# A change to a kernel

A Trainium2 kernel in Tile. Each change is traced through the code before it is run; then its result is given, and at the end why.

## The inputs

From the reference program:

~~~python
kernel_name = 'mk_adj_preln_d2_adj_512_d5d6c1'
def setup_inputs(seed: int = 0):
    np.random.seed(seed)
    _w = jnp.asarray
    def _rec_inputs():
        import jax
        import jax.numpy as jnp
        _gk = jax.random.key(seed)
        x = -0.0002928 + 1 * jax.random.normal(jax.random.fold_in(_gk, 1), (64, 256, 512), jnp.float32)
        _w = (1.0 + jnp.arange(256, dtype=jnp.float32)) ** -0.5
        _w = _w / _w.mean()
        _pij = jnp.clip(0.0625 * _w[:, None] * _w[None, :], 0.0, 1.0)
        _a = jax.random.uniform(jax.random.fold_in(_gk, 2), (256, 256)) < _pij
        _af = _a.astype(jnp.float32)
        adj = _af
        return x, adj
    x, adj = _rec_inputs()
    def _L0_gnn_setup():
        import jax, jax.numpy as jnp
        import numpy as np
        B, N, D, H = (4, 2048, 512, 8)
        HD = D // H
        key = jax.random.key(seed)
        ks = jax.random.split(key, 10)
        x = jax.random.normal(ks[0], (B, N, D), dtype=jnp.float32)
        adj = (jax.random.uniform(ks[1], (N, N)) < 0.1).astype(jnp.float32)
        s = 1.0 / np.sqrt(D)
        Wq = jax.random.normal(ks[2], (D, D), dtype=jnp.float32) * s
        Wk = jax.random.normal(ks[3], (D, D), dtype=jnp.float32) * s
        Wv = jax.random.normal(ks[4], (D, D), dtype=jnp.float32) * s
        Wo = jax.random.normal(ks[5], (D, D), dtype=jnp.float32) * s
        bq = jnp.zeros((D,), jnp.float32)
        bk = jnp.zeros((D,), jnp.float32)
        bv = jnp.zeros((D,), jnp.float32)
        bo = jnp.zeros((D,), jnp.float32)
        return {'x': x, 'adj': adj, 'Wq': Wq, 'bq': bq, 'Wk': Wk, 'bk': bk, 'Wv': Wv, 'bv': bv, 'Wo': Wo, 'bo': bo}
    _L0_gnn_all = _L0_gnn_setup()
    _L0_gnn_in = {k: v for k, v in _L0_gnn_all.items() if k in ('Wq', 'bq', 'Wk', 'bk', 'Wv', 'bv', 'Wo', 'bo', )}
    del _L0_gnn_all
    def _L1_gnn_setup():
        import jax, jax.numpy as jnp
        import numpy as np
        ALPHA = 0.2
        key = jax.random.key(seed)
        k0, k1, k2, k3 = jax.random.split(key, 4)
        B, N, C, F = (64, 1024, 512, 512)
        x = jax.random.normal(k0, (B, N, C), dtype=jnp.float32)
        W = jax.random.normal(k1, (C, F), dtype=jnp.float32) * (1.414 / np.sqrt(C + F))
        a = jax.random.normal(k2, (2 * F, 1), dtype=jnp.float32) * (1.414 / np.sqrt(2 * F + 1))
        beta = jnp.ones((1,), dtype=jnp.float32)
        mask = (jax.random.uniform(k3, (N, N)) < 0.3).astype(jnp.float32)
        return {'x': x, 'W': W, 'a': a, 'beta': beta, 'mask': mask}
    _L1_gnn_all = _L1_gnn_setup()
    _L1_gnn_in = {k: v for k, v in _L1_gnn_all.items() if k in ('W', 'a', 'beta', )}
    del _L1_gnn_all
    return {
        "x": x,
        "adj": adj,
        "L0_gnn_Wq": _L0_gnn_in["Wq"],
        "L0_gnn_bq": _L0_gnn_in["bq"],
        "L0_gnn_Wk": _L0_gnn_in["Wk"],
        "L0_gnn_bk": _L0_gnn_in["bk"],
        "L0_gnn_Wv": _L0_gnn_in["Wv"],
        "L0_gnn_bv": _L0_gnn_in["bv"],
        "L0_gnn_Wo": _L0_gnn_in["Wo"],
        "L0_gnn_bo": _L0_gnn_in["bo"],
        "L1_gnn_W": _L1_gnn_in["W"],
        "L1_gnn_a": _L1_gnn_in["a"],
        "L1_gnn_beta": _L1_gnn_in["beta"],
    }
~~~

## The kernel

This version passes the check below. Parts that the changes do not touch are left out, as marked.

~~~python
from contextlib import ExitStack
import concourse.bass as bass
import concourse.tile as tile
from concourse import mybir
from concourse.masks import make_identity
from concourse._compat import with_exitstack
F32 = mybir.dt.float32
I32 = mybir.dt.int32
AF = mybir.ActivationFunctionType
ALU = mybir.AluOpType
AX = mybir.AxisListType
ENG = mybir.EngineType
PSUM = bass.MemoryType.PSUM
P = 128
EPS = 1e-5
ALPHA = 0.2
SAFE = 1.0e30
@with_exitstack
def kernel_body(ctx: ExitStack, tc: tile.TileContext, x, adj, wq, bq, wk, bk, wv, bv, wo, bo, w, a, beta, out):
    nc = tc.nc
    B, N, D = x.shape
    H = 8
    HD = D // H
    HH = HD // 2
    NT = N // P
    DC = D // P
    QSCALE = 1.0 / 8.0
    NP = B // 2
    assert HD == 64 and N == 256 and D == 512 and B % 2 == 0
    const = ctx.enter_context(tc.tile_pool(name="const", bufs=1))
# ... lines 31 to 37 stand in the diff
        return pools["ps"].tile([P, 512], F32, tag="ps", name=name, bufs=8)
    def two(ps):
        return ps.rearrange("p (j n) -> p j n", j=2)
    main = ExitStack()
    pools["sb"] = main.enter_context(tc.tile_pool(name="sb", bufs=1))
    pools["ps"] = main.enter_context(tc.tile_pool(name="ps", bufs=1, space=PSUM))
    XT, A, QK, V, PT, PP, OT, XR, Y, H2, SC, ATT, ET = ({} for _ in range(13))
    def load(p):
        for g in (2 * p, 2 * p + 1):
            for t in range(NT):
                XT[g, t] = sb([P, D], "xt", f"x_{g}_{t}", 4)
                nc.sync.dma_start(XT[g, t], x[g, t * P:(t + 1) * P, :])
    load(0)
    ident = const.tile([P, P], F32, name="ident")
# ... lines 52 to 61 stand in the diff
        return src.rearrange("(q i s d) f -> q i d s f", q=2, i=4, s=2, d=HH)
    def weight(name, src, permuted=False):
        raw = const.tile([P, 3, 2, N], F32, name=f"{name}_b")
        b12 = blk("set", f"{name}_b12")
        tt = const.tile([P, 4, 2, N], F32, name=f"{name}_t")
        for dst, r, f in ((raw[:, 0], 0, 0), (raw[:, 1], 1, 0), (b12, 0, 1), (raw[:, 2], 1, 1)):
            if permuted:
                for i in range(4):
                    nc.sync.dma_start(dst[i * HH:(i + 1) * HH], wo_rows(src)[r, i, :, :, f * N:(f + 1) * N])
            else:
                nc.sync.dma_start(dst, rows_in_order(src)[r, :, :, f * N:(f + 1) * N])
        b11, b21, b22 = (raw[:, i] for i in range(3))
        t1, t2, t3, t4 = (tt[:, i] for i in range(4))
        nc.vector.tensor_tensor(t1, b12, b11, ALU.subtract)
# ... lines 76 to 84 left out
    WQ, _ = weight("wq", wq)
    WK, _ = weight("wk", wk)
    bq_sb = column("bq", bq)
    bk_sb = column("bk", bk)
    adj_sb = const.tile([P, NT, N], F32, name="adj_sb")
    nc.sync.dma_start(adj_sb, adj.rearrange("(t p) k -> p t k", p=P))
    WV, _ = weight("wv", wv)
    betai = const.tile([P, 3 * P], F32, name="betai")
    war = const.tile([P, 2, D], F32, name="war")
    maskT = const.tile([P, NT, N], F32, name="maskT")
    bo2 = const.tile([P, D], F32, name="bo2")
# ... lines 96 to 98 left out
        nc.scalar.activation(m, m, AF.Exp, scale=-1.0e9)
        ps = bank("maskt")
# ... lines 101 to 104 left out
    def along(ps, cols):
        for c, col in enumerate(cols):
            nc.tensor.transpose(ps[:, c * P:(c + 1) * P], col.to_broadcast([P, P]), ident)
    def project_b():
        WO, b12 = weight("wo", wo, True)
        nc.sync.dma_start(bo2, bo.partition_broadcast(P))
        bvc = sb([P, DC], "bvc", "bvc", 1)
        with nc.allow_non_contiguous_dma(reason="a bias, once"):
            bv_v = bv.rearrange("(q i s d) -> i d q s", q=2, i=4, s=2, d=HH)
            for i in range(4):
                for q in range(2):
# ... lines 116 to 128 stand in the diff
        bt = sb([P, 1], "bt", "beta", 1)
        nc.sync.dma_start(bt, beta.partition_broadcast(P))
        nc.gpsimd.memset(betai, 0.0)
        nc.vector.tensor_scalar(betai[:, P:2 * P], ident, bt, None, ALU.mult)
        wa = sb([P, 2, DC, 2], "wa", "wa", 1)
        for j in range(2):
            aj = sb([P, D], "xr", f"a_{j}", BUFS["xr"])
            nc.sync.dma_start(aj, a[j * D:(j + 1) * D, 0].partition_broadcast(P))
            for c in range(DC):
                for f in range(2):
                    b = ((WW[1], b12), (WW[2], WW[3]))[c // 2][f]
                    prod = sb([P, N], "rec", f"prod_{j}_{c}_{f}")
                    nc.vector.scalar_tensor_tensor(prod, b[:, c % 2, :], 1.0, aj[:, f * N:(f + 1) * N], op0=ALU.mult,
                                                   op1=ALU.mult, accum_out=wa[:, j, c, f:f + 1])
        nc.vector.tensor_tensor(wa[:, :, :, 0], wa[:, :, :, 0], wa[:, :, :, 1], ALU.add)
        for j in range(2):
            ps = bank(f"pwa_{j}")
# ... lines 146 to 215 stand in the diff
            for half in range(2):
                ps = pss[gi, half] = bank(f"tr_{g}_{half}")
                for c in range(2):
                    for t in range(NT):
                        f0 = (2 * half + c) * P
# ... lines 221 to 256 stand in the diff
                for c in range(2):
# ... lines 258 to 275 stand in the diff
                    nc.tensor.matmul(pss[2 * pair + h][:, k * N:(k + 1) * N], qk[hs, 1, k * P:(k + 1) * P],
                                     qk[hs, 0, :], start=True, stop=True)
        for i in range(4):
            pt = PT[b, q, i] = blk("pt", f"pt_{b}_{q}_{i}")
            nc.scalar.activation(pt, two(pss[i]), AF.Exp, scale=QSCALE)
# ... lines 281 to 288 stand in the diff
            for k in range(NT):
                for i in range(4):
                    c0 = i * HD + s * HH
                    nc.tensor.matmul(ps[i * HH:(i + 1) * HH, s * N:(s + 1) * N], v[:, k, c0:c0 + HH],
                                     pts[i][:, k, :], start=(k == 0), stop=(k == NT - 1))
        return ps
    def values(b, q):
        ps = weigh(V.pop((b, q)), [PT.pop((b, q, i)) for i in range(4)], f"{b}_{q}")
        sums = bank(f"sm_{b}_{q}")
        for i in range(4):
# ... lines 299 to 369 stand in the diff
        ET[g] = blk("eT", f"eT_{g}")
        ps = bank(f"at_{g}")
# ... lines 372 to 380 stand in the diff
            h2, eT = H2.pop(g), ET.pop(g)
            for half in range(2):
                ps = pss[gi, half] = bank(f"pz_{g}_{half}")
                for f in range(2):
                    fs = slice((2 * half + f) * P, (2 * half + f + 1) * P)
                    for k in range(NT):
                        nc.tensor.matmul(ps[:, f * N:(f + 1) * N], h2[:, k, fs], eT[:, k, :],
# ... lines 388 to 507 stand in the diff
    def general(src, dst, W, mask):
# ... lines 509 to 515 stand in the diff
        for t in range(NT):
            ps = bank(f"ftr_{t}")
            for c in range(DC):
                nc.tensor.transpose(ps[:, c * P:(c + 1) * P], xn[:, t, c * P:(c + 1) * P], ident)
            nc.scalar.activation(hT[:, :, t * P:(t + 1) * P], ps.rearrange("p (c q) -> p c q", c=DC), AF.Relu)
        qk = []
        for j, bias in enumerate((bq_sb, bk_sb)):
            qk.append(sb([P, DC, N], f"qk{j}", f"fqk{j}", 1))
            for d in range(DC):
                ps = bank(f"fqk_{j}_{d}")
# ... lines 526 to 528 left out
                nc.scalar.activation(qk[j][:, d, :], ps[:, :N], AF.Identity, bias=bias[:, d:d + 1])
# ... lines 530 to 536 left out
        for q in range(2):
            pts = []
            for i in range(4):
# ... lines 540 to 546 left out
                nmax = sb([P, NT], "nmax", f"fnmax_{q}_{i}", 2)
                ssum = sb([P, NT], "ssum", f"fssum_{q}_{i}", 2)
                nc.vector.tensor_reduce(nmax, s, AX.X, ALU.max, negate=True)
                for t in range(NT):
                    nc.scalar.activation(s[:, t, :], s[:, t, :], AF.Exp, bias=nmax[:, t:t + 1],
                                         accum_out=ssum[:, t:t + 1])
                nc.vector.reciprocal(ssum, ssum)
                nc.vector.tensor_tensor(s, s, ssum.unsqueeze(2).to_broadcast([P, NT, N]), ALU.mult)
                pts.append(sb([P, NT, N], "pt", f"fpt_{q}_{i}", 4))
                ps = bank(f"fat_{q}_{i}")
# ... lines 557 to 560 left out
                nc.vector.tensor_copy(pts[i], two(ps))
            ps = weigh(v[:, :, q * N:(q + 1) * N], pts, f"f{q}")
            nc.vector.tensor_copy(oT[:, 2 * q:2 * q + 2, :], two(ps))
        nc.gpsimd.tensor_tensor(xt, xt, bo2.unsqueeze(1).to_broadcast([P, NT, D]), ALU.add)
        for f in range(2):
            Y["f", f] = sb([P, NT, N], f"y{f}", f"fy{f}", 1)
            for t in range(NT):
                ps = bank(f"fo_{t}_{f}")
                for c in range(DC):
# ... lines 570 to 577 stand in the diff
        for f in range(DC):
            ps = bank(f"fz_{f}")
            for k in range(NT):
                nc.tensor.matmul(ps[:, :N], h2[:, k, f * P:(f + 1) * P], eT[:, k, :], start=(k == 0),
                                 stop=(k == NT - 1))
            nc.scalar.copy(zT[:, f, :], ps[:, :N])
        for t in range(NT):
# ... lines 585 to 600 stand in the diff
            pools["ps"] = st.enter_context(tc.tile_pool(name="fps", bufs=1, space=PSUM))
            W = []
            for j, src in enumerate((wq, wk, wv, wo, w)):
                t = sb([P, DC, D], f"w{j}", f"fw{j}", 1)
                if j == 3:
                    for i in range(4):
                        for q in range(2):
                            nc.sync.dma_start(t[i * HH:(i + 1) * HH, 2 * q:2 * q + 2, :], wo_rows(src)[q, i])
                else:
                    nc.sync.dma_start(t, src.rearrange("(c p) f -> p c f", p=P))
                W.append(t)
            mask = sb([P, NT, N], "mask", "fmask", 1)
            nc.vector.tensor_scalar(mask, adj_sb, -1.0, 1.0, ALU.mult, ALU.add)
            nc.vector.tensor_scalar(mask, mask, -1.0e9, None, ALU.mult)
# ... lines 615 to 620 left out
def kernel(**inputs):
# ... lines 622 to 627 left out
    arrays, args = {}, []
    for name in _INS:
        a = _np.ascontiguousarray(inputs[name])
        arrays[f"in_{name}_dram"] = a
        args.append(nc.dram_tensor(f"in_{name}_dram", a.shape, _mybir.dt.from_np(a.dtype), kind="ExternalInput").ap())
    for i, (shape, dtype) in enumerate(_OUTS):
        dt = _mybir.dt.from_np(_np.dtype(dtype))
        args.append(nc.dram_tensor(f"out_{i}_dram", shape, dt, kind="ExternalOutput").ap())
# ... lines 636 to 640 left out
~~~

## The check

Each version is built for the chip and then run in the instruction-level simulator with its race detector on. The run must end, and the outputs must be finite and agree with the reference within bounds. A version can fail by a data race, a semaphore race, a deadlock, NaN or inf, wrong values, a read of memory that it has not written, or a refusal by the build. The simulator fills memory that was never written with NaN and refuses most reads of bytes that still belong to an earlier tile. Tile gives a tile its slot at its first write; tiles of one tag take their slots in the order in which the code first writes them, while other ready work may be reordered; a deadlock over slots is found when the kernel is built. The race detector takes semaphore waits and drains, with what follows from them, as order. Queue order serves between TensorE's matmuls and transposes, except in the row-tile case below; on another engine it does not order a compute instruction's write after an earlier compute instruction's read, whatever the distance. It also counts as data races, when nothing orders them, two engines on one PSUM bank and 32-partition quadrant, reads included; two matmuls from different row tiles of one tiling mode into one bank and quadrant; and two Pool instructions in which different Q7 cores both read or both write the same 16 partitions, the cores being counted from each operand's start partition. A wait on an engine's compute instruction covers its earlier compute instructions. Most reads of SBUF or PSUM bytes last written under another tensor's name are refused, padding included.

## Change 1, to the kernel above

~~~diff
--- before.py
+++ after.py
@@ -31,7 +31,7 @@
     pools = {}
     def sb(shape, tag, name, bufs=2):
         return pools["sb"].tile(shape, F32, tag=tag, name=name, bufs=bufs)
-    BUFS = {"set": 13, "qk": 9, "v": 4, "pt": 4, "y": 4, "xr": 3, "e": 2, "eT": 2, "m": 2, "c": 2, "u": 4}
+    BUFS = {"set": 13, "qk": 8, "v": 4, "pt": 4, "y": 4, "xr": 4, "e": 2, "eT": 2, "m": 2, "c": 3, "u": 4}
     def blk(tag, name):
         return sb([P, 2, N], tag, name, BUFS[tag])
     def bank(name):
@@ -52,10 +52,11 @@
     make_identity(nc, ident)
     ones = const.tile([P, P], F32, name="ones")
     nc.gpsimd.memset(ones, 1.0)
-    mhalf = const.tile([P, NT], F32, name="mhalf")
+    mhalf = const.tile([P, 2 * NT], F32, name="mhalf")
     nc.gpsimd.memset(mhalf, -0.5)
-    acc = const.tile([P, 2, N], F32, name="acc")
+    acc = const.tile([P, N], F32, name="acc")
     nc.gpsimd.memset(acc, 0.0)
+    gsums = const.tile([P, B * NT], F32, name="gsums")
     def rows_in_order(src):
         return src.rearrange("(r c p) f -> r p c f", r=2, c=2)
     def wo_rows(src):
@@ -116,13 +117,13 @@
                     nc.sync.dma_start(bvc[i * HH:(i + 1) * HH, 2 * q:2 * q + 2], bv_v[i, :, q, :])
         ps = bank("pbo")
         for c in range(DC):
-            cb = sb([P, P], "dg", f"bvb_{c}")
+            cb = sb([P, P], "rec", f"bvb_{c}")
             nc.vector.tensor_scalar(cb, ones, bvc[:, c:c + 1], None, ALU.mult)
             for f in range(2):
                 b = ((WO[1], b12), (WO[2], WO[3]))[c // 2][f]
                 nc.tensor.matmul(ps[:, f * N:(f + 1) * N], cb, b[:, c % 2, :], start=(c == 0 and f == 0),
                                  stop=(c == DC - 1), skip_group_check=True)
-        nc.vector.tensor_tensor(bo2, bo2, ps, ALU.add)
+        nc.vector.scalar_tensor_tensor(bo2, bo2, -1.0, ps, op0=ALU.add, op1=ALU.add)
         return WO
     def project_a():
         WW, b12 = weight("w", w)
@@ -146,70 +147,70 @@
             along(ps, [wa[:, j, c, 0:1] for c in range(DC)])
             nc.vector.tensor_copy(war[:, j, :], ps)
         return WW
-    def moments(tiles, name):
-        st = sb([P, NT, 6], "st", f"st_{name}", 3)
-        mv = sb([P, NT, 2], "mv", f"mv_{name}", 3)
-        rstd = sb([P, NT], "rstd", f"rstd_{name}", 3)
-        nmr = sb([P, NT], "nmr", f"nmr_{name}", 3)
-        for t in range(NT):
-            if isinstance(tiles[t], tuple):
-                st2 = sb([P, 2, 6], "st2", f"st2_{name}_{t}", 4)
-                for f in range(2):
-                    nc.vector.bn_stats(st2[:, f, :], tiles[t][f])
-                nc.vector.bn_aggr(mv[:, t, :], st2)
-            else:
-                nc.vector.bn_stats(st[:, t, :], tiles[t])
-                nc.vector.bn_aggr(mv[:, t, :], st[:, t, :])
-        nc.vector.tensor_scalar(rstd, mv[:, :, 1], EPS, None, ALU.add)
-        nc.gpsimd.tensor_tensor(rstd, rstd, mhalf, ALU.pow)
-        nc.vector.scalar_tensor_tensor(nmr, mv[:, :, 0], -1.0, rstd, op0=ALU.mult, op1=ALU.mult)
-        return rstd, nmr
-    def unit(name, mm, put11, put12, put21, put22):
-        st = {}
-        def first():
-            st["a"] = bank(f"{name}_p1")
-            mm(1, st["a"], True)
-            st["u2"] = blk("u", f"{name}_u2")
-            nc.scalar.copy(st["u2"], two(st["a"]))
-        def fourth():
-            st["d"] = bank(f"{name}_p4")
-            mm(4, st["d"], True)
-        def second():
-            mm(2, st["a"], False)
-            put11(st["a"])
-        def sixth():
-            c = bank(f"{name}_p6")
-            mm(6, c, True)
-            nc.vector.tensor_tensor(st["u2"], two(c), st["u2"], ALU.add)
-        def seventh():
-            c = bank(f"{name}_p7")
-            mm(7, c, True)
-            st["u3"] = blk("u", f"{name}_u3")
-            nc.vector.tensor_tensor(st["u3"], two(c), st["u2"], ALU.add)
-        def fifth():
-            st["b"] = bank(f"{name}_p5")
-            mm(5, st["b"], True)
-            put22(st["b"], st["u3"])
-            put21(st["d"], st["u3"])
-        def third():
-            mm(3, st["b"], False)
-            put12(st["b"], st["u2"])
-        return [first, fourth, second, sixth, seventh, fifth, third]
-    def combine(s, a21=None, a22=None):
-        v, sub, add = nc.vector, ALU.subtract, ALU.add
-        for i, kind in ((7, "s3"), (5, "s1"), (6, "s2"), (3, "s4")):
-            s[i] = blk("set", f"{kind}_{s['name']}")
-        a21(s[7], sub, s[1])
-        a22(s[5], add, s["a21"])
-        v.tensor_tensor(s[6], s[5], s[1], sub)
-        v.tensor_tensor(s[3], s[2], s[6], sub)
-    def norm(p):
-        for g in (2 * p, 2 * p + 1):
-            rstd, nmr = moments([XT[g, t] for t in range(NT)], f"x{g}")
-            for t in range(NT):
-                nc.scalar.activation(XT[g, t], XT[g, t], AF.Identity, bias=nmr[:, t:t + 1], scale=rstd[:, t:t + 1])
-    def norm_t(p):
-        s = A["h", p] = {"name": f"h{p}"}
+    MV = {}
+    def stats(key, n, i, f, src):
+        if key not in MV:
+            MV[key] = (sb([P, n, 2, 6], f"st{n}", f"st_{key}"), sb([P, n, 2], f"mv{n}", f"mv_{key}"))
+        nc.vector.bn_stats(MV[key][0][:, i, f, :], src)
+    def scales(key, pieces):
+        st, mv = MV.pop(key)
+        n = mv.shape[1]
+        for i in range(n):
+            nc.vector.bn_aggr(mv[:, i, :], st[:, i, :pieces, :])
+        rstd = sb([P, n], f"rstd{n}", f"rstd_{key}")
+        mr = sb([P, n], f"mr{n}", f"mr_{key}")
+        nc.gpsimd.tensor_scalar(rstd, mv[:, :, 1], EPS, 1.0, ALU.add, ALU.mult)
+        nc.gpsimd.tensor_tensor(rstd, rstd, mhalf[:, :n], ALU.pow)
+        nc.gpsimd.tensor_tensor(mr, mv[:, :, 0], rstd, ALU.mult)
+        return rstd, mr
+    def minus(mr, key):
+        n = mr.shape[1]
+        nmr = sb([P, n], f"nmr{n}", f"nmr_{key}")
+        nc.scalar.mul(nmr, mr, -1.0)
+        return nmr
+    class Unit:
+        def __init__(self, name, mm):
+            self.name, self.mm = name, mm
+        def p(self, i):
+            if i in (2, 3):
+                self.mm(i, self.a if i == 2 else self.b, False)
+                return
+            ps = bank(f"{self.name}_p{i}")
+            setattr(self, {1: "a", 4: "d", 5: "b", 6: "k", 7: "k"}[i], ps)
+            self.mm(i, ps, True)
+            if i == 1:
+                self.u2 = blk("u", f"{self.name}_u2")
+                nc.scalar.copy(self.u2, two(ps))
+            if i == 6:
+                nc.vector.tensor_tensor(self.u2, two(ps), self.u2, ALU.add)
+            if i == 7:
+                self.u3 = blk("u", f"{self.name}_u3")
+                nc.vector.tensor_tensor(self.u3, two(ps), self.u2, ALU.add)
+    class Nothing:
+        def __getattr__(self, name):
+            return lambda *args: None
+    def blocks(key, name):
+        s = A[key] = {"name": name}
+        return s
+    def combine_31(s, a21, a22):
+        s[7] = blk("set", f"s3_{s['name']}")
+        a21(s[7], ALU.subtract, s[1])
+        s[5] = blk("set", f"s1_{s['name']}")
+        a22(s[5], ALU.add, s["a21"])
+    def combine_2(s):
+        s[6] = blk("set", f"s2_{s['name']}")
+        nc.vector.tensor_tensor(s[6], s[5], s[1], ALU.subtract)
+    def combine_4(s):
+        s[3] = blk("set", f"s4_{s['name']}")
+        nc.vector.tensor_tensor(s[3], s[2], s[6], ALU.subtract)
+    BLOCK = (1, 2, "a21", 4)
+    def x_stats(p, i):
+        stats(f"x{p}", 2 * NT, i, 0, XT[2 * p + i // NT, i % NT])
+    def x_normal(p, sc, i):
+        xt = XT[2 * p + i // NT, i % NT]
+        nc.scalar.activation(xt, xt, AF.Identity, bias=sc[1][:, i:i + 1], scale=sc[0][:, i:i + 1])
+    def x_t(p):
+        s = blocks(("h", p), f"h{p}")
         pss = {}
         for gi in range(2):
             g = 2 * p + gi
@@ -221,36 +222,41 @@
                         nc.tensor.transpose(ps[:, c * N + t * P:c * N + (t + 1) * P], XT[g, t][:, f0:f0 + P], ident)
                 dst = blk("set", f"h_{g}_{half}")
                 nc.scalar.activation(dst, two(ps), AF.Relu)
-                s[(1, 2, "a21", 4)[2 * gi + half]] = dst
+                s[BLOCK[2 * gi + half]] = dst
         def relu_of(ps):
             return lambda dst, op, other: nc.vector.scalar_tensor_tensor(dst, two(ps), 0.0, other, op0=ALU.max, op1=op)
-        combine(s, relu_of(pss[1, 0]), relu_of(pss[1, 1]))
+        combine_31(s, relu_of(pss[1, 0]), relu_of(pss[1, 1]))
         for g in (2 * p, 2 * p + 1):
             for t in range(NT):
                 XT.pop((g, t))
-    def unit_qk(p, ft):
-        s = A["h", p]
-        def mm(i, ps, start):
-            for j, wj in enumerate((WQ, WK)):
-                for c in range(2):
-                    nc.tensor.matmul(ps[:, j * N:(j + 1) * N], wj[i][:, c, ft * P:(ft + 1) * P], s[i][:, c, :],
-                                     start=(start and j == 0 and c == 0), stop=(c == 1), skip_group_check=True)
-        def new(gi, fh):
-            d = 2 * fh + ft
-            QK[2 * p + gi, d] = blk("qk", f"qk_{2 * p + gi}_{d}")
-            return QK[2 * p + gi, d], (bq_sb[:, d:d + 1], bk_sb[:, d:d + 1])
-        def put11(ps):
-            dst, bias = new(0, 0)
+    class UnitQK(Unit):
+        def __init__(self, p, ft):
+            s = A["h", p]
+            self.pair, self.ft = p, ft
+            def mm(i, ps, start):
+                for j, wj in enumerate((WQ, WK)):
+                    for c in range(2):
+                        nc.tensor.matmul(ps[:, j * N:(j + 1) * N], wj[i][:, c, ft * P:(ft + 1) * P], s[i][:, c, :],
+                                         start=(start and j == 0 and c == 0), stop=(c == 1), skip_group_check=True)
+            super().__init__(f"qk_{p}_{ft}", mm)
+        def new(self, gi, fh):
+            d = 2 * fh + self.ft
+            dst = QK[2 * self.pair + gi, d] = blk("qk", f"qk_{2 * self.pair + gi}_{d}")
+            return dst, (bq_sb[:, d:d + 1], bk_sb[:, d:d + 1])
+        def put11(self):
+            dst, bias = self.new(0, 0)
             for j in range(2):
-                nc.scalar.activation(dst[:, j, :], ps[:, j * N:(j + 1) * N], AF.Identity, bias=bias[j])
-        def put(gi, fh):
-            def do(ps, u):
-                dst, bias = new(gi, fh)
-                for j in range(2):
-                    nc.vector.scalar_tensor_tensor(dst[:, j, :], ps[:, j * N:(j + 1) * N], bias[j], u[:, j, :],
-                                                   op0=ALU.add, op1=ALU.add)
-            return do
-        return unit(f"qk_{p}_{ft}", mm, put11, put(0, 1), put(1, 0), put(1, 1))
+                nc.scalar.activation(dst[:, j, :], self.a[:, j * N:(j + 1) * N], AF.Identity, bias=bias[j])
+        def put(self, gi, fh, ps, u):
+            dst, bias = self.new(gi, fh)
+            for j in range(2):
+                nc.vector.scalar_tensor_tensor(dst[:, j, :], ps[:, j * N:(j + 1) * N], bias[j], u[:, j, :],
+                                               op0=ALU.add, op1=ALU.add)
+        def put2(self):
+            self.put(1, 1, self.b, self.u3)
+            self.put(1, 0, self.d, self.u3)
+        def put12(self):
+            self.put(0, 1, self.b, self.u2)
     def nodes_mm(s, wj):
         def mm(i, ps, start):
             for t in range(NT):
@@ -258,18 +264,24 @@
                     nc.tensor.matmul(ps[:, t * N:(t + 1) * N], s[i][:, c, t * P:(t + 1) * P], wj[i][:, c, :],
                                      start=(start and t == 0 and c == 0), stop=(c == 1), skip_group_check=True)
         return mm
-    def unit_v(p):
-        def new(gi, fh):
-            V[2 * p + gi, fh] = blk("v", f"v_{2 * p + gi}_{fh}")
-            return V[2 * p + gi, fh]
-        def put(gi, fh):
-            return lambda ps, u: nc.vector.tensor_tensor(new(gi, fh), two(ps), u, ALU.add)
-        return unit(f"v_{p}", nodes_mm(A["h", p], WV), lambda ps: nc.scalar.copy(new(0, 0), two(ps)),
-                    put(0, 1), put(1, 0), put(1, 1))
-    def scores(b, q):
+    class UnitV(Unit):
+        def __init__(self, p):
+            self.pair = p
+            super().__init__(f"v_{p}", nodes_mm(A["h", p], WV))
+        def new(self, gi, fh):
+            dst = V[2 * self.pair + gi, fh] = blk("v", f"v_{2 * self.pair + gi}_{fh}")
+            return dst
+        def put11(self):
+            nc.scalar.copy(self.new(0, 0), two(self.a))
+        def put2(self):
+            nc.vector.tensor_tensor(self.new(1, 1), two(self.b), self.u3, ALU.add)
+            nc.vector.tensor_tensor(self.new(1, 0), two(self.d), self.u3, ALU.add)
+        def put12(self):
+            nc.vector.tensor_tensor(self.new(0, 1), two(self.b), self.u2, ALU.add)
+    def scores(b, q, between=None):
         pss = [bank(f"sc_{b}_{q}_{i}") for i in range(4)]
         for pair in range(2):
-            qk = QK[b, 2 * q + pair]
+            qk = QK.pop((b, 2 * q + pair))
             for k in range(NT):
                 for h in range(2):
                     hs = slice(h * HD, (h + 1) * HD)
@@ -281,8 +293,8 @@
             nc.gpsimd.tensor_tensor(pt, pt, maskT, ALU.mult)
             pp = PP[b, q, i] = sb([P, N], "pp", f"pp_{b}_{q}_{i}", 4)
             nc.gpsimd.tensor_tensor(pp, pt[:, 0, :], pt[:, 1, :], ALU.add)
-        for pair in range(2):
-            QK.pop((b, 2 * q + pair))
+            if between and i in between:
+                between[i]()
     def weigh(v, pts, name):
         ps = bank(f"av_{name}")
         for s in range(2):
@@ -299,71 +311,80 @@
             nc.tensor.matmul(sums[i * HH:(i + 1) * HH, :N], ones[:, :HH], PP.pop((b, q, i)), start=True, stop=True)
         rec = sb([P, N], "rec", f"rec_{b}_{q}")
         nc.vector.reciprocal(rec, sums[:, :N])
-        nc.vector.tensor_tensor(acc[:, 0, :], sums[:, :N], acc[:, 0, :], ALU.add)
-        nc.gpsimd.tensor_tensor(acc[:, 1, :], acc[:, 1, :], rec, ALU.add)
+        nc.vector.tensor_tensor(acc, sums[:, :N], acc, ALU.add)
         OT[b, q] = blk("set", f"oT_{b}_{q}")
         nc.vector.tensor_tensor(OT[b, q], two(ps), rec.unsqueeze(1).to_broadcast([P, 2, N]), ALU.mult)
-    def combine_o(p):
-        s = A["o", p] = {"name": f"o{p}"}
-        for i, key in ((1, (0, 0)), (2, (0, 1)), ("a21", (1, 0)), (4, (1, 1))):
-            s[i] = OT.pop((2 * p + key[0], key[1]))
+        return lambda: nc.gpsimd.tensor_tensor(acc, acc, rec, ALU.add)
+    def o_blocks(p):
+        s = blocks(("o", p), f"o{p}")
+        for i, (gi, q) in zip(BLOCK, ((0, 0), (0, 1), (1, 0), (1, 1))):
+            s[i] = OT.pop((2 * p + gi, q))
         def of(src):
             return lambda dst, op, other: nc.gpsimd.tensor_tensor(dst, src, other, op)
-        combine(s, of(s["a21"]), of(s[4]))
+        combine_31(s, of(s["a21"]), of(s[4]))
     def residual(p, gi, fh):
         g = 2 * p + gi
         r = XR[g, fh] = blk("xr", f"xr_{g}_{fh}")
         nc.sync.dma_start(r, x[g].rearrange("(t p) c -> p t c", p=P)[:, :, fh * N:(fh + 1) * N])
         nc.gpsimd.tensor_tensor(r, r, bo2[:, fh * N:(fh + 1) * N].unsqueeze(1).to_broadcast([P, 2, N]), ALU.add)
-    def unit_o(p):
-        def new(gi, fh):
-            g = 2 * p + gi
-            Y[g, fh] = blk("y", f"y_{g}_{fh}")
-            return Y[g, fh], XR.pop((g, fh))
-        def put11(ps):
-            y, r = new(0, 0)
-            nc.vector.tensor_tensor(y, two(ps), r, ALU.add)
-        def put22(ps, u):
-            y, r = new(1, 1)
+    class UnitO(Unit):
+        def __init__(self, p):
+            self.pair = p
+            super().__init__(f"o_{p}", nodes_mm(A["o", p], WO))
+        def new(self, gi, fh):
+            g = 2 * self.pair + gi
+            y = Y[g, fh] = blk("y", f"y_{g}_{fh}")
+            return y, XR.pop((g, fh))
+        def put11(self):
+            y, r = self.new(0, 0)
+            nc.vector.tensor_tensor(y, two(self.a), r, ALU.add)
+        def put(self, gi, fh, ps, u):
+            y, r = self.new(gi, fh)
             nc.vector.tensor_tensor(y, two(ps), u, ALU.add)
             nc.vector.tensor_tensor(y, y, r, ALU.add)
-        def put(gi, fh):
-            def do(ps, u):
-                y, r = new(gi, fh)
-                nc.vector.tensor_tensor(two(ps), two(ps), u, ALU.add)
-                nc.vector.tensor_tensor(y, two(ps), r, ALU.add)
-            return do
-        return unit(f"o_{p}", nodes_mm(A.pop(("o", p)), WO), put11, put(0, 1), put(1, 0), put22)
-    def gat_nodes(g):
-        rstd, nmr = moments([(Y[g, 0][:, t, :], Y[g, 1][:, t, :]) for t in range(NT)], f"y{g}")
+        def put_in(self, gi, fh, ps, u):
+            y, r = self.new(gi, fh)
+            nc.vector.tensor_tensor(two(ps), two(ps), u, ALU.add)
+            nc.vector.tensor_tensor(y, two(ps), r, ALU.add)
+        def put2(self):
+            self.put(1, 1, self.b, self.u3)
+            self.put_in(1, 0, self.d, self.u3)
+        def put12(self):
+            self.put_in(0, 1, self.b, self.u2)
+    def y_stats(g, fh):
+        for t in range(NT):
+            stats(f"y{g}", NT, t, fh, Y[g, fh][:, t, :])
+    def normal(g, rstd, mr):
+        nmr = minus(mr, f"y{g}")
         h2 = H2[g] = sb([P, NT, D], "h2", f"h2_{g}")
-        sc = SC[g] = sb([P, NT, 2], "s12", f"s12_{g}", 3)
+        SC[g] = sb([P, NT, 2], "s12", f"s12_{g}", 3)
         for t in range(NT):
             for f in range(2):
                 nc.scalar.activation(h2[:, t, f * N:(f + 1) * N], Y[g, f][:, t, :], AF.Relu, bias=nmr[:, t:t + 1],
                                      scale=rstd[:, t:t + 1])
-            for j in range(2):
-                pr = sb([P, D], "m", f"pr_{g}_{t}_{j}", BUFS["m"])
-                nc.vector.scalar_tensor_tensor(pr, h2[:, t, :], 1.0, war[:, j, :], op0=ALU.mult, op1=ALU.mult,
-                                               accum_out=sc[:, t, j:j + 1])
+    def node_sums(g, t):
+        for j in range(2):
+            pr = sb([P, D], "c", f"pr_{g}_{t}_{j}", BUFS["c"])
+            nc.vector.scalar_tensor_tensor(pr, H2[g][:, t, :], 1.0, war[:, j, :], op0=ALU.mult, op1=ALU.mult,
+                                           accum_out=SC[g][:, t, j:j + 1])
     def gat_scores(g):
         sc = SC.pop(g)
         ps = bank(f"pe_{g}")
         along(ps, [sc[:, t, 1:2] for t in range(NT)])
         e = ATT[g] = blk("e", f"e_{g}")
         for t in range(NT):
-            nc.scalar.activation(e[:, t, :], ps[:, :N], AF.Identity, bias=sc[:, t, 0:1])
+            nc.vector.scalar_tensor_tensor(e[:, t, :], ps[:, :N], sc[:, t, 0:1], adj_sb[:, t, :], op0=ALU.add,
+                                           op1=ALU.mult)
         nc.vector.scalar_tensor_tensor(e, e, ALPHA, e, op0=ALU.mult, op1=ALU.max)
-        nc.vector.tensor_tensor(e, e, adj_sb, ALU.mult)
-        nmax = sb([P, NT], "gmax", f"gmax_{g}", 3)
-        ssum = sb([P, NT], "gsum", f"gsum_{g}", 3)
-        nc.vector.tensor_reduce(nmax, e, AX.X, ALU.max, negate=True)
-        for t in range(NT):
-            nc.scalar.activation(e[:, t, :], e[:, t, :], AF.Exp, bias=nmax[:, t:t + 1],
-                                 accum_out=ssum[:, t:t + 1])
-        nc.vector.reciprocal(ssum, ssum)
-        for t in range(NT):
-            nc.vector.scalar_tensor_tensor(e[:, t, :], e[:, t, :], ssum[:, t:t + 1],
+    def gat_exp(g):
+        for t in range(NT):
+            i = NT * g + t
+            nc.scalar.activation(ATT[g][:, t, :], ATT[g][:, t, :], AF.Exp, accum_out=gsums[:, i:i + 1])
+    def gat_divide(e, sums, name):
+        rec = sb([P, NT], "grec", f"grec_{name}", 3)
+        nc.vector.reciprocal(rec, sums)
+        for t in range(NT):
+            nc.vector.scalar_tensor_tensor(e[:, t, :], e[:, t, :], rec[:, t:t + 1],
                                            betai[:, (1 - t) * P:(3 - t) * P], op0=ALU.mult, op1=ALU.add)
     def gat_t(g):
         e = ATT.pop(g)
@@ -372,9 +393,9 @@
         for k in range(NT):
             for t in range(NT):
                 nc.tensor.transpose(ps[:, k * N + t * P:k * N + (t + 1) * P], e[:, t, k * P:(k + 1) * P], ident)
-        nc.vector.tensor_copy(ET[g], two(ps))
+        nc.scalar.copy(ET[g], two(ps))
     def gat_z(p):
-        s = A["z", p] = {"name": f"z{p}"}
+        s = blocks(("z", p), f"z{p}")
         pss = {}
         for gi in range(2):
             g = 2 * p + gi
@@ -388,120 +409,259 @@
                                          start=(k == 0), stop=(k == NT - 1))
                 dst = blk("set", f"z_{g}_{half}")
                 nc.scalar.copy(dst, two(ps))
-                s[(1, 2, "a21", 4)[2 * gi + half]] = dst
+                s[BLOCK[2 * gi + half]] = dst
         def of(ps):
             return lambda dst, op, other: nc.vector.tensor_tensor(dst, two(ps), other, op)
-        combine(s, of(pss[1, 0]), of(pss[1, 1]))
-    def unit_w(p):
-        def elu(src, gi, fh):
-            g = 2 * p + gi
+        combine_31(s, of(pss[1, 0]), of(pss[1, 1]))
+    class UnitW(Unit):
+        def __init__(self, p):
+            self.pair, self.o = p, {}
+            super().__init__(f"w_{p}", nodes_mm(A.pop(("z", p)), WW))
+        def elu(self, gi, fh, src, o=None):
+            g = 2 * self.pair + gi
             m = blk("m", f"m_{g}_{fh}")
             nc.scalar.activation(m, src, AF.Relu, scale=-1.0)
             nc.scalar.activation(m, m, AF.Exp, scale=-1.0)
-            nc.vector.scalar_tensor_tensor(m, m, -1.0, Y.pop((g, fh)), op0=ALU.add, op1=ALU.add)
-            o = blk("c", f"o_{g}_{fh}")
-            nc.vector.scalar_tensor_tensor(o, src, 0.0, m, op0=ALU.max, op1=ALU.add)
+            o = o or blk("c", f"o_{g}_{fh}")
+            nc.vector.scalar_tensor_tensor(o, src, 0.0, Y.pop((g, fh)), op0=ALU.max, op1=ALU.add)
+            self.o[gi, fh] = (o, m)
+        def finish(self, gi, fh, eng):
+            g = 2 * self.pair + gi
+            o, m = self.o[gi, fh]
+            eng.tensor_tensor(o, o, m, ALU.add)
             nc.sync.dma_start(out[g].rearrange("(t p) c -> p t c", p=P)[:, :, fh * N:(fh + 1) * N], o)
-        def put22(ps, u):
-            c = blk("c", f"c22_{p}")
-            nc.vector.tensor_tensor(c, two(ps), u, ALU.add)
-            elu(c, 1, 1)
-        def put(gi, fh):
-            def do(ps, u):
-                nc.vector.tensor_tensor(two(ps), two(ps), u, ALU.add)
-                elu(two(ps), gi, fh)
-            return do
-        return unit(f"w_{p}", nodes_mm(A.pop(("z", p)), WW), lambda ps: elu(two(ps), 0, 0), put(0, 1), put(1, 0),
-                    put22)
-    def run(steps):
-        for step in steps:
-            step()
+        def put11(self):
+            self.elu(0, 0, two(self.a))
+        def put2(self):
+            c = blk("c", f"o_{2 * self.pair + 1}_1")
+            nc.vector.tensor_tensor(c, two(self.b), self.u3, ALU.add)
+            nc.vector.tensor_tensor(two(self.d), two(self.d), self.u3, ALU.add)
+            self.elu(1, 1, c, c)
+            self.elu(1, 0, two(self.d))
+        def put12(self):
+            nc.vector.tensor_tensor(two(self.b), two(self.b), self.u2, ALU.add)
+            self.elu(0, 1, two(self.b))
+    def whole(u):
+        for i in (1, 4, 6, 2):
+            u.p(i)
+        u.put11()
+        u.p(7)
+        u.p(5)
+        u.put2()
     with tc.manual_schedule(engines={ENG.PE}):
-        norm(0)
-        norm_t(0)
-        ua, ub = unit_qk(0, 0), unit_qk(0, 1)
-        run(ua[:6])
-        run(ub[:1])
-        run(ua[6:])
-        run(ub[1:6])
+        for i in range(2 * NT):
+            x_stats(0, i)
+        sc = scales("x0", 1)
+        sc = sc[0], minus(sc[1], "x0")
+        for i in range(2 * NT):
+            x_normal(0, sc, i)
+        x_t(0)
+        s = A["h", 0]
+        combine_2(s)
+        combine_4(s)
+        load(1)
+        ua, ub, uv = UnitQK(0, 0), UnitQK(0, 1), UnitV(0)
+        whole(ua)
+        ub.p(1)
+        ua.p(3)
+        ua.put12()
+        for i in (4, 6, 2):
+            ub.p(i)
+        ub.put11()
+        ub.p(7)
+        ub.p(5)
+        ub.put2()
         masks()
-        uv = unit_v(0)
-        run(uv[:1])
-        run(ub[6:])
-        run(uv[1:6])
+        ub.p(3)
+        ub.put12()
+        scores(0, 0)
+        whole(uv)
         WO = project_b()
-        run(uv[6:])
+        uv.p(3)
+        uv.put12()
         A.pop(("h", 0))
-        if NP > 1:
-            load(1)
-            norm(1)
         WW = None
-        for p in range(NP + 2):
-            now, nxt, prev, last = p < NP, p + 1 < NP, 0 <= p - 1 < NP, 0 <= p - 2 < NP
-            g0, g1 = 2 * p, 2 * p + 1
-            if now:
-                scores(g0, 0)
-            if prev:
-                combine_o(p - 1)
-                residual(p - 1, 0, 0)
-                residual(p - 1, 1, 1)
-                residual(p - 1, 1, 0)
-            uw = unit_w(p - 2) if last else []
-            run(uw[:6])
-            if now:
-                values(g0, 0)
-                scores(g0, 1)
-            run(uw[6:])
-            uo = unit_o(p - 1) if prev else []
-            run(uo[:6])
-            if prev:
-                residual(p - 1, 0, 1)
-            if nxt:
-                norm_t(p + 1)
-            if now:
-                values(g0, 1)
-                scores(g1, 0)
-            run(uo[6:])
-            if prev:
-                gat_nodes(g0 - 2)
-                gat_nodes(g1 - 2)
-            ua, ub, uv = (unit_qk(p + 1, 0), unit_qk(p + 1, 1), unit_v(p + 1)) if nxt else ([], [], [])
-            run(ua[:6])
-            if now:
-                values(g1, 0)
-                scores(g1, 1)
-            if p == 0:
-                WW = project_a()
-            run(ua[6:])
-            if prev:
-                gat_scores(g0 - 2)
-                gat_scores(g1 - 2)
-            if p + 2 < NP:
-                load(p + 2)
-            run(ub[:6])
-            if prev:
-                gat_t(g0 - 2)
-                gat_t(g1 - 2)
-            if now:
-                values(g1, 1)
-            run(ub[6:])
-            run(uv[:6])
-            if p + 2 < NP:
-                norm(p + 2)
-            if prev:
-                gat_z(p - 1)
-            run(uv[6:])
-            A.pop(("h", p + 1), None)
-    bad = sb([P, 2], "bad", "bad", 1)
-    for j in range(2):
+        with tc.manual_schedule(engines={ENG.DVE, ENG.Activation, ENG.Pool}):
+            nothing = Nothing()
+            for p in range(NP + 2):
+                now, nxt, prev, last = p < NP, p + 1 < NP, 0 <= p - 1 < NP, 0 <= p - 2 < NP
+                g0, g1 = 2 * p, 2 * p + 1
+                b0, b1 = g0 - 2, g1 - 2
+                add = None
+                if now and p > 0:
+                    scores(g0, 0)
+                uw = UnitW(p - 2) if last else nothing
+                uw.p(1)
+                if nxt:
+                    x_stats(p + 1, 0)
+                    x_stats(p + 1, 1)
+                uw.p(4)
+                if nxt:
+                    x_stats(p + 1, 2)
+                    x_stats(p + 1, 3)
+                uw.p(6)
+                uw.p(2)
+                uw.put11()
+                uw.p(7)
+                uw.p(5)
+                uw.put2()
+                uw.finish(0, 0, nc.gpsimd)
+                if nxt:
+                    xsc = scales(f"x{p + 1}", 1)
+                if prev:
+                    o_blocks(p - 1)
+                if now:
+                    add = values(g0, 0)
+                    scores(g0, 1, {1: add})
+                if p == 0:
+                    WW = project_a()
+                uw.p(3)
+                if prev:
+                    combine_2(A["o", p - 1])
+                if nxt:
+                    xsc = xsc[0], minus(xsc[1], f"x{p + 1}")
+                    x_normal(p + 1, xsc, 0)
+                    x_normal(p + 1, xsc, 1)
+                uo = UnitO(p - 1) if prev else nothing
+                uo.p(1)
+                uw.finish(1, 1, nc.vector)
+                uw.put12()
+                uw.finish(1, 0, nc.vector)
+                if nxt:
+                    x_normal(p + 1, xsc, 2)
+                    x_normal(p + 1, xsc, 3)
+                uo.p(4)
+                if prev:
+                    combine_4(A["o", p - 1])
+                uo.p(6)
+                uw.finish(0, 1, nc.vector)
+                uo.p(2)
+                uo.put11()
+                if nxt:
+                    x_t(p + 1)
+                if p + 2 < NP:
+                    load(p + 2)
+                uo.p(7)
+                if nxt:
+                    combine_2(A["h", p + 1])
+                if prev:
+                    y_stats(b0, 0)
+                uo.p(5)
+                uo.put2()
+                A.pop(("o", p - 1), None)
+                if now:
+                    add = values(g0, 1)
+                def scales_1():
+                    add()
+                    if prev:
+                        S1[0] = scales(f"y{b1}", 2)
+                def scales_0():
+                    if prev:
+                        S1[1] = scales(f"y{b0}", 2)
+                S1 = {}
+                if prev:
+                    y_stats(b1, 1)
+                    y_stats(b1, 0)
+                if nxt:
+                    combine_4(A["h", p + 1])
+                uo.p(3)
+                uo.put12()
+                if prev:
+                    y_stats(b0, 1)
+                if now:
+                    scores(g1, 0, {1: scales_1, 3: scales_0})
+                elif prev:
+                    S1[0] = scales(f"y{b1}", 2)
+                    S1[1] = scales(f"y{b0}", 2)
+                ua, ub, uv = (UnitQK(p + 1, 0), UnitQK(p + 1, 1), UnitV(p + 1)) if nxt else (nothing,) * 3
+                ua.p(1)
+                ua.p(4)
+                if prev:
+                    normal(b1, *S1[0])
+                ua.p(6)
+                if prev:
+                    node_sums(b1, 0)
+                    node_sums(b1, 1)
+                ua.p(2)
+                ua.put11()
+                if prev:
+                    normal(b0, *S1[1])
+                ua.p(7)
+                if prev:
+                    node_sums(b0, 0)
+                ua.p(5)
+                ua.put2()
+                if now:
+                    add = values(g1, 0)
+                    scores(g1, 1, {1: add})
+                if prev:
+                    node_sums(b0, 1)
+                ua.p(3)
+                ua.put12()
+                ub.p(1)
+                if prev:
+                    gat_scores(b1)
+                    gat_scores(b0)
+                ub.p(4)
+                if prev:
+                    gat_exp(b1)
+                    gat_exp(b0)
+                ub.p(6)
+                ub.p(2)
+                ub.put11()
+                ub.p(7)
+                if prev:
+                    for g in (b1, b0):
+                        gat_divide(ATT[g], gsums[:, NT * g:NT * (g + 1)], g)
+                ub.p(5)
+                ub.put2()
+                if now:
+                    values(g1, 1)()
+                uv.p(1)
+                if prev:
+                    gat_t(b1)
+                    gat_t(b0)
+                ub.p(3)
+                ub.put12()
+                uv.p(4)
+                uv.p(6)
+                uv.p(2)
+                uv.put11()
+                if now:
+                    for gi, fh in ((0, 0), (1, 1), (1, 0), (0, 1)):
+                        residual(p, gi, fh)
+                uv.p(7)
+                uv.p(5)
+                uv.put2()
+                if prev:
+                    gat_z(p - 1)
+                uv.p(3)
+                uv.put12()
+                if prev:
+                    combine_2(A["z", p - 1])
+                    combine_4(A["z", p - 1])
+                A.pop(("h", p + 1), None)
+    def shifted_scores(g):
+        gat_scores(g)
+        e = ATT[g]
+        nmax = sb([P, NT], "gmax", f"gmax_{g}", 3)
+        ssum = sb([P, NT], "gsum", f"gsum_{g}", 3)
+        nc.vector.tensor_reduce(nmax, e, AX.X, ALU.max, negate=True)
+        for t in range(NT):
+            nc.scalar.activation(e[:, t, :], e[:, t, :], AF.Exp, bias=nmax[:, t:t + 1],
+                                 accum_out=ssum[:, t:t + 1])
+        gat_divide(e, ssum, g)
+    bad = sb([P, 3], "bad", "bad", 1)
+    for j, (src, op, bound) in enumerate(((acc, ALU.is_le, SAFE), (gsums, ALU.is_le, SAFE),
+                                          (gsums, ALU.is_ge, 1.0 / SAFE))):
         ok = sb([P, N], "rec", f"ok_{j}")
-        nc.vector.tensor_scalar(ok, acc[:, j, :], SAFE, None, ALU.is_le)
-        nc.vector.tensor_reduce(bad[:, j:j + 1], ok, AX.X, ALU.min)
+        nc.vector.tensor_scalar(ok[:, :src.shape[-1]], src, bound, None, op)
+        nc.vector.tensor_reduce(bad[:, j:j + 1], ok[:, :src.shape[-1]], AX.X, ALU.min)
     nc.vector.tensor_scalar(bad, bad, -1.0, 1.0, ALU.mult, ALU.add)
     ps = bank("count")
-    nc.tensor.matmul(ps[:1, :2], ones[:, :1], bad, start=True, stop=True)
+    nc.tensor.matmul(ps[:1, :3], ones[:, :1], bad, start=True, stop=True)
     count = const.tile([1, 1], F32, name="count_f")
-    nc.vector.tensor_reduce(count, ps[:1, :2], AX.X, ALU.add)
+    nc.vector.tensor_reduce(count, ps[:1, :3], AX.X, ALU.add)
     flag = const.tile([1, 1], I32, name="flag")
     nc.vector.tensor_copy(flag, count)
     main.close()
@@ -509,7 +669,10 @@
         xt = sb([P, NT, D], "x", "fx", 1)
         nc.sync.dma_start(xt, src)
         xn = sb([P, NT, D], "xn", "fxn", 1)
-        rstd, nmr = moments([xt[:, t, :] for t in range(NT)], "fx")
+        for t in range(NT):
+            stats("fx", NT, t, 0, xt[:, t, :])
+        rstd, mr = scales("fx", 1)
+        nmr = minus(mr, "fx")
         for t in range(NT):
             nc.scalar.activation(xn[:, t, :], xt[:, t, :], AF.Identity, bias=nmr[:, t:t + 1], scale=rstd[:, t:t + 1])
         hT = sb([P, DC, N], "hT", "fhT", 1)
@@ -570,8 +733,12 @@
                     nc.tensor.matmul(ps[:, :N], oT[:, c, t * P:(t + 1) * P], W[3][:, c, f * N:(f + 1) * N],
                                      start=(c == 0), stop=(c == DC - 1))
                 nc.vector.tensor_tensor(Y["f", f][:, t, :], ps[:, :N], xt[:, t, f * N:(f + 1) * N], ALU.add)
-        gat_nodes("f")
-        gat_scores("f")
+        for f in range(2):
+            y_stats("f", f)
+        normal("f", *scales("yf", 2))
+        for t in range(NT):
+            node_sums("f", t)
+        shifted_scores("f")
         gat_t("f")
         h2, eT = H2.pop("f"), ET.pop("f")
         zT = sb([P, DC, N], "zT", "fzT", 1)
@@ -585,16 +752,15 @@
             ps = bank(f"fg_{t}")
             for c in range(DC):
                 nc.tensor.matmul(ps, zT[:, c, t * P:(t + 1) * P], W[4][:, c, :], start=(c == 0), stop=(c == DC - 1))
-            m = sb([P, D], "m", f"fm_{t}", 2)
+            m = sb([P, D], "fm", f"fm_{t}", 2)
             nc.scalar.activation(m, ps, AF.Relu, scale=-1.0)
             nc.scalar.activation(m, m, AF.Exp, scale=-1.0)
             o = sb([P, D], "o", f"fo_{t}", 2)
-            nc.vector.tensor_scalar(o, ps, 0.0, -1.0, ALU.max, ALU.add)
-            nc.vector.tensor_tensor(o, o, m, ALU.add)
+            nc.vector.scalar_tensor_tensor(o, ps, 0.0, m, op0=ALU.max, op1=ALU.add)
             for f in range(2):
                 nc.vector.tensor_tensor(o[:, f * N:(f + 1) * N], o[:, f * N:(f + 1) * N], Y["f", f][:, t, :], ALU.add)
             nc.sync.dma_start(dst[:, t, :], o)
-    again = nc.values_load(flag, min_val=0, max_val=2 * P)
+    again = nc.values_load(flag, min_val=0, max_val=3 * P)
     with tc.If(again > 0):
         with ExitStack() as st:
             pools["sb"] = st.enter_context(tc.tile_pool(name="fsb", bufs=1))
~~~

### Trace

1. Hunks in order.
- `BUFS`: qk 9→8, xr 3→4, c 2→3.
- `mhalf` 2→4 columns, `acc` [P,2,N]→[P,N], new `gsums` [P, B*NT].
- `project_b`: `cb` moves to tag "rec"; `bo2` gains a −1.
- `moments` becomes `stats`/`scales`/`minus`; closures become `Unit` classes; `combine` is split.
- `x_t`, `UnitQK`, `UnitV`, `scores(between)`, `values` (returns a Pool add), `UnitO`.
- GAT: `normal`, `node_sums` (tag "c"), `gat_scores`, `gat_exp` without a maximum, `gat_divide`; `gat_t` copies on ScalarE.
- `UnitW`: `elu` and `finish` split. The loop is reordered under manual order for DVE, Activation and Pool.
- Tail: three flags; the fallback uses the new helpers.

2. ELU with the −1. `bo2` becomes bo + projection − 1, so Y is one too low. LayerNorm ignores a common shift. The output is max(src,0) + Y + exp(−relu(−src)), and the −1 inside Y completes ELU. In `put2`, `elu(1, 1, c, c)` first writes m from c, then overwrites c with max(c,0)+Y; the ScalarE read comes first in code and is a tracked dependency. The fallback adds the same `bo2` to `xt` and drops its own −1. This closes.

3. Block products. `combine_31` gives s7 = a21−s1 and s5 = a21+a22; then s6 = s5−s1 and s3 = s2−s6, as before. In `Unit.p`, i=1 copies P1 to u2 before p(2) accumulates into the same bank, and p(6) adds into u2. p(7) makes u3. `put2` reads b before p(3) accumulates into b, and alters only d in place. Nothing else starts a group in b between p(5) and p(3), since b stays live to `put12`. The has_written bits therefore still mark P5 when P3 arrives.

4. Softmax. `gat_scores` multiplies by adj before the leaky step; adj is 0 or 1, so the result equals the earlier order. `gat_exp` writes `gsums` column 2g+t; g runs 0..63, so columns 0..127 are each written once, before `gat_divide` reads columns 2g..2g+1. The last reads cover exactly 128 columns, and `ok[:, :src.shape[-1]]` is read only where written. The normalised scores are moderate, so exp stays finite. The PSUM score is the only PSUM input of its Vector instruction.

5. Statistics. `x_stats` fills st[:, i, 0, :] and `scales(..., 1)` reads only `:1`; the unwritten second piece stays unread. For y both f are written before `scales(..., 2)`: b1 by `y_stats(b1, 1)` and `(b1, 0)`, b0 by `(b0, 0)` and `(b0, 1)` after `uo.put12()`. Pool operands are all SBUF and start at partition 0, so the Pool core conflict does not arise. `mhalf[:, :n]` has 4 columns for n=4.

6. Can manual order on four engines deadlock? A dependency on earlier code cannot form a cycle; only a slot released by later code can. The live counts follow, taking the free slot pool that Tile describes.
- qk: after `scores(g1, 0)` six of eight tiles are free and ua needs four; `scores(g1, 1)` precedes ub, which needs the other four.
- set: at the loop start 7 z blocks and 4 oT, 11. After `x_t`, 6 h plus the dead a21 plus o7, o5, o3 and one oT reach at most 11. At `values(g1, 1)`, 7 h + 4 oT = 11. At `gat_z`, h3 + 4 oT + 6 z = 11. All are under 13.
- v: all four are popped by `values(g1, 1)` before `uv.put11`. y: the four old tiles are read in uw before `uo.put11`. xr: all four are consumed before the four `residual` calls, and at p=0 `aj` is finished earlier.

7. Tag m has 2 slots, but m00, m11 and m10 are written before `uw.finish(0, 0, nc.gpsimd)`. Does ScalarE block for ever on m10? The finish needs o00 from DVE and m00 from ScalarE, both issued before m10. Pool's earlier work depends only on earlier code. Pool reaches the finish independently, frees m00, and ScalarE goes on. m01 waits for m11, freed by `finish(1, 1, nc.vector)` before `put12`. For c, o00, o11 and o10 fill three slots; o01 waits for the output DMA of o00, which waits only on the Pool finish. No cycle.

8. PSUM, 8 banks. `scores(g0, 1)` sees uw.b, two from `values`, and four: 7. `x_t` takes four beside uo.d. `scores(g1, 1)` sees ua.b + 2 + 4 = 7. `gat_z` takes four beside uv.b. Readers follow in code order, so no bank waits on a later one.

9. rec has two slots. Each `add` runs inside the next `scores` (at i=1), or immediately for `values(g1, 1)()`, so at most one old rec is held when a new one is written. `scales_1` looks up `add` late, but at its call `add` is still that of `values(g0, 1)`. DVE and Pool writes of `acc` are ordered by Tile's tracked dependencies. At p=64, `now` is false, so the `elif` supplies S1; at p=65 `prev` is false and `nothing` absorbs the calls.

10. Space. Printed const tiles: five weights 71,680; adj, maskT, bo2 6,144; war 4,096; betai 1,536; acc 1,024; ident and ones 1,024; gsums 512; small ones about 160: 86,176. Pool sb: set 26,624; qk 16,384; xt, v, pt, y, xr, u, h2 at 8,192 each, 57,344; e, eT, m, pp 16,384; c 6,144; rec 2,048: 124,928. Small tiles padded to 32 bytes come to about 1,440. The total is about 212,544, against about 212,800 (the Trainium skill's SBUF page gives about 208 KiB as usable on trn2). About 300 bytes remain. Relative to before: qk −2,048, xr and c +4,096, dg −1,024, acc −1,024, gsums +512, small tiles about +250, so growth is about 770 bytes. The total fits on the printed tiles; `column` and `masks` are partly left out.

11. The fallback pool gains "c" (6,144) because `pr` no longer shares "m" with `fm`. The tags come to about 121 KiB with two score tiles assumed, below the roughly 123.8 KiB beside const; the score tile's buffer count is left out. No overflow is shown.

12. Loads. `x_t(p+1)` pops XT before `load(p + 2)`, and the initial `load(1)` follows `x_t(0)`, so four xt slots suffice and `x_stats` always reads loaded tiles.

13. No failure follows from the printed lines. The riskiest new access is m10's write with both m slots held, closed by `uw.finish(0, 0, nc.gpsimd)` on a separate queue with only earlier inputs. The main residual risk is a build refusal over the narrow SBUF margin. The forecast is a pass.

Verdict before the run: it passes the check (chance of passing: 75 in 100).

### Result

The version passed the check. It also gave the right result on a Trainium2 chip.

## Why change 1 passed

A near version was refused by the build:

~~~text
ValueError: I-143: Engine Pool is invalid for TensorScalarPtr instruction. Must be DVE. A scalar_tensor_tensor runs only on the Vector engine (DVE), and the compiler refuses the program. Use nc.vector.scalar_tensor_tensor
  line 797, in kernel: kernel_body(tc, *args)
  line 448, in kernel_body: sc = scales("x0", 1)
  line 164, in scales: nc.gpsimd.scalar_tensor_tensor(nmr, mv[:, :, 0], -1.0, rstd, op0=ALU.mult, op1=ALU.mult)
~~~

From that version to this one (the hunks that bear on the fault; 13 others are left out):

~~~diff
--- before.py
+++ after.py
@@ -159,9 +159,14 @@
             nc.vector.bn_aggr(mv[:, i, :], st[:, i, :pieces, :])
         rstd = sb([P, n], f"rstd{n}", f"rstd_{key}")
-        nmr = sb([P, n], f"nmr{n}", f"nmr_{key}")
+        mr = sb([P, n], f"mr{n}", f"mr_{key}")
         nc.gpsimd.tensor_scalar(rstd, mv[:, :, 1], EPS, 1.0, ALU.add, ALU.mult)
         nc.gpsimd.tensor_tensor(rstd, rstd, mhalf[:, :n], ALU.pow)
-        nc.gpsimd.scalar_tensor_tensor(nmr, mv[:, :, 0], -1.0, rstd, op0=ALU.mult, op1=ALU.mult)
-        return rstd, nmr
+        nc.gpsimd.tensor_tensor(mr, mv[:, :, 0], rstd, ALU.mult)
+        return rstd, mr
+    def minus(mr, key):
+        n = mr.shape[1]
+        nmr = sb([P, n], f"nmr{n}", f"nmr_{key}")
+        nc.scalar.mul(nmr, mr, -1.0)
+        return nmr
     class Unit:
         def __init__(self, name, mm):
@@ -350,5 +355,6 @@
         for t in range(NT):
             stats(f"y{g}", NT, t, fh, Y[g, fh][:, t, :])
-    def normal(g, rstd, nmr):
+    def normal(g, rstd, mr):
+        nmr = minus(mr, f"y{g}")
         h2 = H2[g] = sb([P, NT, D], "h2", f"h2_{g}")
         SC[g] = sb([P, NT, 2], "s12", f"s12_{g}", 3)
@@ -447,4 +453,5 @@
             x_stats(0, i)
         sc = scales("x0", 1)
+        sc = sc[0], minus(sc[1], "x0")
         for i in range(2 * NT):
             x_normal(0, sc, i)
@@ -509,36 +516,37 @@
                 if p == 0:
                     WW = project_a()
-                w.p(3)
+                uw.p(3)
                 if prev:
                     combine_2(A["o", p - 1])
                 if nxt:
+                    xsc = xsc[0], minus(xsc[1], f"x{p + 1}")
                     x_normal(p + 1, xsc, 0)
                     x_normal(p + 1, xsc, 1)
-                o = UnitO(p - 1) if prev else nothing
-                o.p(1)
-                w.put12()
-                w.finish(1, 1, nc.vector)
-                w.finish(1, 0, nc.vector)
+                uo = UnitO(p - 1) if prev else nothing
+                uo.p(1)
+                uw.finish(1, 1, nc.vector)
+                uw.put12()
+                uw.finish(1, 0, nc.vector)
                 if nxt:
                     x_normal(p + 1, xsc, 2)
                     x_normal(p + 1, xsc, 3)
-                o.p(4)
+                uo.p(4)
                 if prev:
                     combine_4(A["o", p - 1])
-                o.p(6)
-                w.finish(0, 1, nc.vector)
-                o.p(2)
-                o.put11()
+                uo.p(6)
+                uw.finish(0, 1, nc.vector)
+                uo.p(2)
+                uo.put11()
                 if nxt:
                     x_t(p + 1)
                 if p + 2 < NP:
                     load(p + 2)
-                o.p(7)
+                uo.p(7)
                 if nxt:
                     combine_2(A["h", p + 1])
                 if prev:
                     y_stats(b0, 0)
-                o.p(5)
-                o.put2()
+                uo.p(5)
+                uo.put2()
                 A.pop(("o", p - 1), None)
                 if now:
@@ -667,5 +672,6 @@
         for t in range(NT):
             stats("fx", NT, t, 0, xt[:, t, :])
-        rstd, nmr = scales("fx", 1)
+        rstd, mr = scales("fx", 1)
+        nmr = minus(mr, "fx")
         for t in range(NT):
             nc.scalar.activation(xn[:, t, :], xt[:, t, :], AF.Identity, bias=nmr[:, t:t + 1], scale=rstd[:, t:t + 1])
~~~

The easiest place to break is `scales`, which moves the epsilon add and the mean·rstd product from VectorE to Pool. The kernel before the change formed the negated product with one `nc.vector.scalar_tensor_tensor(nmr, ...)`. The near version issued that same operation as `nc.gpsimd.scalar_tensor_tensor(nmr, mv[:, :, 0], -1.0, rstd, ...)`, and the build refused it at the first call, `sc = scales("x0", 1)`. The deciding rule comes from the message: a scalar_tensor_tensor runs only on the Vector engine.

This version splits the operation. `nc.gpsimd.tensor_tensor(mr, mv[:, :, 0], rstd, ALU.mult)` is a two-tensor form, which the build accepted on Pool. `minus` then supplies the sign with `nc.scalar.mul(nmr, mr, -1.0)` on ScalarE. The product is the same −mean·rstd.

Each caller is adapted: `sc[0], minus(sc[1], "x0")`, the `xsc` line inside the loop, `normal`, and the fallback's `nmr = minus(mr, "fx")`. Without that step `x_normal` would use +mean·rstd as its bias (not run).

The near version stopped at this refusal, so its other differences, such as `w.put12()` ahead of `w.finish(1, 1, nc.vector)`, were never tested.

The trace in hindsight. No step decided the real risk. Step 5 checked only memory and start partition ("Pool operands are all SBUF"), not whether each operation is legal on Pool, and step 13 named m10's slot and the SBUF margin instead.

Step 9 is false: "At p=64" and "at p=65". B is 64, so NP is 32; `now` first fails at p=32, and `prev` fails at p=33.

Step 6 is false at "6 h plus the dead a21": `x_t` writes 1, 2, a21, 4, 7 and 5, so a21 is one of the six. With three o blocks and one oT the count is 10.

Step 10's sums recount to 212,544 bytes, about 300 under the limit. It and step 11 rested partly on left-out lines; the pass settles that space fits and that slots do not deadlock.

To carry over. When a change moves small arithmetic from VectorE to Pool, check that each instruction form is accepted there: scalar_tensor_tensor is refused, so a split must carry its sign or scale too, in this kernel at every caller.
